# A change to a kernel

A Trainium2 kernel in Tile. Each change is traced through the code before it is run; then its result is given, and at the end why.

## The inputs

From the reference program:

~~~python
kernel_name = 'mk_sandwich_d2_jaxref_r8_917bb6'
~~~

The reference program's inputs, by name, type and shape:

~~~text
L0_attn_x: float32 [2, 1024, 256]
L0_attn_wq_codes: float32 [256, 2048]
L0_attn_wq_scales: float32 [8, 2048]
L0_attn_bq: float32 [2048]
L0_attn_wk_codes: float32 [256, 2048]
L0_attn_wk_scales: float32 [8, 2048]
L0_attn_bk: float32 [2048]
L0_attn_wv_codes: float32 [256, 2048]
L0_attn_wv_scales: float32 [8, 2048]
L0_attn_bv: float32 [2048]
L0_attn_wo_codes: float32 [2048, 256]
L0_attn_wo_scales: float32 [64, 256]
L0_attn_bo: float32 [256]
L0_ffn_gate_w: float32 [704, 256]
L0_ffn_up_w: float32 [704, 256]
L0_ffn_down_w: float32 [256, 704]
L0_ffn_gate_s: float32 [704]
L0_ffn_up_s: float32 [704]
L0_ffn_down_s: float32 [256]
L1_attn_w_attn: float32 [256, 768]
L1_attn_b_attn: float32 [768]
L1_attn_w_proj: float32 [256, 256]
L1_attn_b_proj: float32 [256]
L1_ffn_gate_w: float32 [16, 256]
L1_ffn_Wg: float32 [16, 256, 128]
L1_ffn_Wu: float32 [16, 256, 128]
L1_ffn_Wd: float32 [16, 128, 256]
L1_ffn_sWg: float32 [256, 256]
L1_ffn_sWu: float32 [256, 256]
L1_ffn_sWd: float32 [256, 256]
~~~

## The kernel

This version passes the check below. Parts that the changes do not touch are left out, as marked.

~~~python
import heapq
import math
from contextlib import ExitStack, nullcontext
import concourse.bass as bass
import concourse.tile as tile
from concourse import mybir
from concourse.masks import make_identity
F32 = mybir.dt.float32
F16 = mybir.dt.float16
BF16 = mybir.dt.bfloat16
I32 = mybir.dt.int32
AF = mybir.ActivationFunctionType
ALU = mybir.AluOpType
AX = mybir.AxisListType
PSUM = bass.MemoryType.PSUM
DRAM = bass.MemoryType.DRAM
P = 128
B, T, D = 2, 1024, 256
NT = T // P
H0, HD0 = 16, 128
# ... lines 21 to 25 left out
EPS = 1e-5
# ... lines 27 to 44 left out
PAD = 480
L1_LEAD = 7
SHIFT_LAG = 2
AV_LAG = 2
L0_DVE = ((0.0, 0.1), (0.0, 0.1), (0, 0.1))
HURRY = 75
LIST = False
# ... lines 52 to 57 stand in the diff
FFN1_AT = (246, 0.65)
QKV_AT = ((136, 160), 2.2)
L1_AT = (149, 173)
L1_RATE = (1.6, 1.5)
LAST = 6
EW_AT = (262, 253, 251, 256, 262, 259, 311, 295)
ED_AT = 292
R_AT = (255, 258, 258, 260)
MOE_AT = (291, 0.95)
X3_AT = (241, 247, 223, 249)
FIN_LAG = (2, 2, 2)
# ... lines 69 to 77 stand in the diff
WS1 = 16.0
SC1 = 0.5
WSM = 64.0
class Net:
    def __init__(self, tc, args, stop="x4"):
# ... lines 83 to 89 stand in the diff
        nc.vector.tensor_scalar(v, var, eps, None, op0=ALU.add)
        w = sp.tile([P, 2, NT], F32, name="rs_w")[:, :, :n]
        nc.vector.tensor_scalar(w[:, 1, :].bitcast(I32), v.bitcast(I32), -0.5, RS_START, op0=ALU.mult, op1=ALU.add)
        nc.vector.tensor_mul(w[:, 0, :], v, w[:, 1, :])
        h = sp.tile([P, NT], F32, name="rs_t")[:, :n]
# ... lines 95 to 101 stand in the diff
    def stats(self, src, n):
        nc, sp = self.nc, self.small
        mv = sp.tile([P, 4, 2], F32, name="ln_mv")
        for i in range(n):
            st = sp.tile([P, 6], F32, name="ln_st")
            nc.vector.bn_stats(st, src(i))
            nc.vector.bn_aggr(mv[:, i, :], st)
        r = self.rstd(mv[:, :n, 1], EPS, n)
        return mv, r
# ... lines 111 to 122 left out
    def rows(self, ap, t0, n):
        return ap[t0 * P : (t0 + n) * P, :].rearrange("(t p) d -> p t d", p=P)
    def ln_hl(self, x, xn):
        mv, r = self.stats(lambda i: x[:, i, :], 2)
        for j in range(2):
            self.nc.vector.tensor_scalar(xn[:, j, :], x[:, j, :], mv[:, j, 0:1], r[:, j : j + 1],
                                         op0=ALU.subtract, op1=ALU.mult)
        hl = self.work.tile([P, 4 * D], F16, name="ln_hl", bufs=2)
        self.split(hl, xn, self.nc.gpsimd)
        return hl
    def ln_T(self, layer, b, t0, hl):
        if t0 % 4 == 0:
            self.xT[layer, b, t0 // 4] = self.new_xT(layer, b, t0 // 4)
        self.stored.add(("T", layer, b, t0))
        return self.transpose(self.xT[layer, b, t0 // 4], t0 % 4, hl)
# ... lines 138 to 141 left out
    def ln_load(self, layer, b, t0):
        st = []
        def load():
            assert layer == 0 or (layer, b, t0) in self.stored
            x = self.new_y()
            with self.gate():
                self.nc.sync.dma_start(x, self.rows(self.x[layer, b, t0 // 4], t0 % 4, 2))
            st.append(x)
        def norm():
# ... lines 151 to 156 stand in the diff
            mv = self.small.tile([P, NT, 2], F32, name="ln_mv8", bufs=1)
            for i in range(NT):
                st = self.small.tile([P, 6], F32, name="ln_st")
                nc.vector.bn_stats(st, xs[i // 2][:, i % 2, :])
                nc.vector.bn_aggr(mv[:, i, :], st)
            r = self.rstd(mv[:, :, 1], EPS, NT)
            nb = self.small.tile([P, NT], F32, name="ln_nb", bufs=1)
            ready = nc.vector.scalar_tensor_tensor(nb, mv[:, :, 0], -1.0, r, op0=ALU.mult, op1=ALU.mult)
            for i in range(0, NT, 2):
# ... lines 166 to 168 left out
                for j in range(2):
                    if i < 6:
                        nc.vector.tensor_scalar(x[:, j, :], x[:, j, :], mv[:, i + j, 0:1], r[:, i + j : i + j + 1],
                                                op0=ALU.subtract, op1=ALU.mult)
# ... lines 173 to 175 left out
                hl = self.new_hl()[:, : 4 * D]
                self.split(hl, x, nc.gpsimd if i < 4 else nc.vector)
                self.mark = self.transpose(xT, i % 4, hl)
        return ready
    def new_xT(self, *key):
# ... lines 181 to 183 left out
        t = self.work.tile([P, 4, 4, P], F16, name="xa" if a else "xb", bufs=2)
        return t
    def split(self, hl, x, eng):
        hl = hl.rearrange("p (t a d) -> p t a d", t=2, a=2)
        self.nc.scalar.copy(hl[:, :, 0, :], x)
        eng.tensor_sub(hl[:, :, 1, :], x, hl[:, :, 0, :])
    def transpose(self, xT, i, hl):
        return self.nc.sync.dma_start_transpose(out=xT[:, i : i + 2, :, :].rearrange("p t f q -> p (t f) q"), in_=hl)
    def gate(self):
        return self.tc.issue_after(self.mark.ins) if self.mark else nullcontext()
    def new_y(self):
# ... lines 195 to 201 stand in the diff
        self.n_e1 += 1
        if self.n_e1 % 4 < 2:
            return self.e1x[:, self.n_e1 % 4]
        return self.work.tile([P, 2, 512], F32, name="e1", bufs=2)
    def new_e(self):
        return self.work.tile([P, T], F32, name="e", bufs=3)
    def new_hl(self):
        return self.work.tile([P, 2 * T], F16, name="hl", bufs=4)
    def ln_add(self, layer, b, t0, y):
        with self.tc.high_priority(offset=LN_HURRY):
            self._ln_add(layer, b, t0, y)
    def _ln_add(self, layer, b, t0, y):
# ... lines 214 to 216 left out
        with self.gate():
            nc.sync.dma_start(x, self.rows(self.x[layer, b, half], o, 2))
        mv, r = self.stats(lambda i: y[:, i, :], 2)
        for j in range(2):
            nc.vector.tensor_scalar(y[:, j, :], y[:, j, :], mv[:, j, 0:1], r[:, j : j + 1],
                                    op0=ALU.subtract, op1=ALU.mult)
        add = nc.vector if layer == 3 and b == 1 else nc.gpsimd
        add.tensor_add(y, y, x)
        if layer < 3:
            if o == 0:
                self.x[layer + 1, b, half] = self.dram.tile([4 * P, D], F32, name="x_d", bufs=12)
            hl = self.ln_hl(y, x) if layer < 2 or b == 1 else None
            def put():
                nc.sync.dma_start(self.rows(self.x[layer + 1, b, half], o, 2), y)
                self.stored.add((layer + 1, b, t0))
                if hl is not None:
                    self.ln_T(layer + 1, b, t0, hl)
            self.after(LN_LAG[b], put)
        else:
            nc.sync.dma_start(self.rows(self.out[b], t0, 2), y)
    def split_w(self, dst_hi, dst_lo, src, scale):
        nc = self.nc
        nc.scalar.activation(dst_hi, src, AF.Copy, scale=scale)
        nc.vector.scalar_tensor_tensor(dst_lo, src, scale, dst_hi, op0=ALU.mult, op1=ALU.subtract)
    def setup(self, ctx):
        nc, tc = self.nc, self.tc
        self.const = ctx.enter_context(tc.tile_pool(name="const", bufs=1))
        self.small = ctx.enter_context(tc.tile_pool(name="small", bufs=4))
        self.work = ctx.enter_context(tc.tile_pool(name="work", bufs=1))
        self.dram = ctx.enter_context(tc.tile_pool(name="dram", bufs=2, space=DRAM))
        self.pss = ctx.enter_context(tc.tile_pool(name="pss", bufs=2, space=PSUM))
        self.psa = ctx.enter_context(tc.tile_pool(name="psa", bufs=2, space=PSUM))
        self.psp = ctx.enter_context(tc.tile_pool(name="psp", bufs=2, space=PSUM))
        c = self.const
        c.tile([P, PAD // 4], F32, name="pad")
        self.ident_f = c.tile([P, P], F32, name="ident32")
        make_identity(nc, self.ident_f)
        self.zero = c.tile([P, 8 * 33], BF16, name="zero")
        nc.gpsimd.memset(self.zero, 0.0)
        self.xT = {}
        self.later = []
# ... lines 258 to 264 stand in the diff
        self.x0 = [self.new_y() for _ in range(3)] + [self.work.tile([P, 2, D], F32, name="xr", bufs=XR)]
        for i, x in enumerate(self.x0):
            self.nc.sync.dma_start(x, self.rows(self.x_in[0], 2 * i, 2))
        self.mark = None
    def presplit(self):
        nc = self.nc
        self.pre = {}
        todo = []
        for name, src, scale in (("wa", self.wa_in, WS1), ("eg", self.eg_in, WSM),
# ... lines 274 to 277 left out
            elif name == "eg":
                d = self.pre["ew"] = self.dram.tile([P, NE, 2, 2, D], F16, name="pre_ew", bufs=1)
            else:
                d = self.pre[name] = self.dram.tile([P, 2, n], F16, name="pre_" + name, bufs=1)
            for c in range(0, n, 512):
                def f(t, d=d, c=c, scale=scale, part=part):
                    hl = self.work.tile([P, 1024], F16, name="hl_w")
                    if part is None:
                        v = hl.rearrange("p (a f) -> p a f", a=2)
                        self.split_w(v[:, 0, :], v[:, 1, :], t, scale)
                        nc.sync.dma_start(d[:, :, c : c + 512], v)
                    else:
                        v = hl.rearrange("p (e a f) -> p e a f", e=2, a=2)
                        self.split_w(v[:, :, 0, :], v[:, :, 1, :], t.rearrange("p (e f) -> p e f", e=2), scale)
                        nc.sync.dma_start(d[:, c // D : c // D + 2, part, :, :].rearrange("p e a f -> p e (a f)"),
                                          hl.rearrange("p (e x) -> p e x", e=2))
                todo.append((src[:, c : c + 512], f))
        return self.staged(todo[:3]), self.staged(todo[3:])
    def staged(self, todo):
        prev = []
        def step(src, f):
            if len(prev) == 2 or (prev and f is None):
                t, g = prev.pop(0)
# ... lines 301 to 306 left out
    def l0_setup(self):
        nc, c = self.nc, self.const
        self.bqkv = c.tile([P, 3, H0], F32, name="bqkv")
        nc.sync.dma_start(self.bqkv, self.bqkv_in)
        nc.vector.tensor_scalar(self.bqkv[:, 0, :], self.bqkv[:, 0, :], SC0, None, op0=ALU.mult)
        self.bv16 = c.tile([P, 2, H0], F16, name="bv16")
# ... lines 313 to 327 left out
        ss = self.work.tile([32, H0 // 2, 256], F32, name="w_s", tag="PT", bufs=3)
        nc.sync.dma_start(ss, self.w_scales.rearrange("g r f -> r g f"))
        self.w_b = self.work.tile([32, H0 // 2, 256], BF16, name="w_b", tag="l1_q", bufs=L1Q_BUFS)
        nc.vector.tensor_copy(self.w_b, ss)
        self.wq, self.wo, self.wd = {}, {}, {}
# ... lines 333 to 342 left out
        nc.sync.dma_start(self.bp_row, self.bp.unsqueeze(0))
        return self.ffn_scales()
    def l0_dequant(self, dst, codes, sc, n):
        nc = self.nc
        ps = self.psa.tile([P, 512], F32, name="psy", bufs=1)
        for k in range(2):
# ... lines 349 to 354 stand in the diff
        cs = w.tile([P, 2, 4, 256], F32, name="w_c", bufs=2)
        sb = self.w_b[:, pair, :]
        nc.sync.dma_start(cs, self.w_codes[pair].rearrange("k p n f -> p k n f"))
        d = self.wd[pair] = self.dram.tile([P, 4, 512], BF16, name="w_d", bufs=8)
        def kqv(n):
            self.l0_dequant(t[:, n, :, :], cs[:, :, n, :], sb, n)
            if n == 2:
                with self.gate():
                    nc.sync.dma_start(d[:, 0:3, :], t.rearrange("p n k f -> p n (k f)"))
        def o():
            t = self.wo[0, pair] = w.tile([P, 2, D], BF16, name="wo", bufs=2)
            self.l0_dequant(t, cs[:, :, 3, :], sb, 3)
            with self.gate():
                nc.sync.dma_start(d[:, 3, :], t.rearrange("p k f -> p (k f)"))
        def bias():
            ps = self.psp.tile([P, 512], F32, name="psp")
# ... lines 371 to 382 left out
        t = self.wo[ps, pair] = self.work.tile([P, 2, D], BF16, name="wo", bufs=2)
# ... lines 384 to 386 left out
        d = self.dram.tile([1, D], F32, name="bo_d", bufs=1)
        nc.sync.dma_start(d, self.bo_row)
        nc.sync.dma_start(self.bo_bc, d.to_broadcast([P, D]))
    def l0_qk(self, st, which, c):
        nc = self.nc
        h = st["h"]
# ... lines 393 to 399 stand in the diff
                                 start=(kt == 0 and j == 0), stop=(kt == 1 and j == 1))
        if which == 0 and self.by_pool(2):
            self.scaled(dst[:, 0, sl], dst[:, 1, sl], ps, SC0, bias)
        elif which == 0:
            nc.scalar.activation(dst[:, 0, sl], ps, AF.Identity, scale=SC0, bias=bias)
            nc.vector.tensor_scalar(ps, ps, SC0, bias, op0=ALU.mult, op1=ALU.add)
# ... lines 406 to 408 left out
        else:
            nc.scalar.activation(dst[:, 0, sl], ps, AF.Identity, bias=bias)
            nc.vector.scalar_tensor_tensor(dst[:, 1, sl], ps, bias, dst[:, 0, sl],
                                           op0=ALU.add, op1=ALU.subtract)
        if which == 1 and c == 1 and st.get("keep"):
# ... lines 414 to 418 left out
    def scaled(self, hi, lo, ps, scale=None, bias=None):
# ... lines 420 to 423 left out
            self.nc.scalar.activation(t, ps, AF.Identity, bias=bias, scale=scale)
        if len(hi.shape) == 3:
            t = t.rearrange("p (t f) -> p t f", t=4)
        self.nc.scalar.copy(hi, t)
        self.nc.gpsimd.tensor_sub(lo, t, hi)
    def l0_v(self, st, t4):
# ... lines 430 to 436 stand in the diff
                    nc.tensor.matmul(ps[:, P * i : P * i + P],
                                     self.xT[0, st["b"], t4][:, i, 2 * j + kt, :],
                                     st["w"]()[:, 2, kt, (h % 2) * P : (h % 2) * P + P],
                                     start=(kt == 0 and j == 0), stop=(kt == 1 and j == 1))
        pv = ps.rearrange("p (t f) -> p t f", t=4)
        sl = slice(4 * t4, 4 * t4 + 4)
# ... lines 443 to 447 left out
        if t4 == 1 and st.get("keep"):
            self.kv_store(st, "v")
    def new_kv(self, which):
        return self.work.tile([P, 2, T], F16, name=which, bufs=2)
    def kv_store(self, st, which):
        d = self.kv[which, st["b"], st["h"]] = self.dram.tile([P, 2 * T], F16, name=which + "_d", bufs=H0)
        src = st[which] if which == "k" else st[which + "_t"]
        with self.gate():
            self.nc.sync.dma_start(d, src.rearrange("p a t -> p (a t)"))
    def kv_load(self, st, which):
        t = self.new_kv(which)
        with self.gate():
            self.nc.sync.dma_start(t.rearrange("p a t -> p (a t)"), self.kv[which, st["b"], st["h"]])
        self.set_kv(st, which, t)
    def set_kv(self, st, which, t):
        st[which] = t if which == "k" else t.rearrange("p a (t f) -> p a t f", t=8)
        st[which + "_t"] = t
    def l0_soft(self, st, qt):
        nc = self.nc
        q, k = st["q"], st["k"]
        ps = self.pss.tile([P, T], F32, name="pss")
# ... lines 469 to 474 left out
        with self.tc.high_priority(offset=HURRY):
            nm = self.small.tile([P, 1], F32, name="nm")
# ... lines 477 to 479 left out
    def numer(self, hl, e, hi_dve, lo_dve):
        nc = self.nc
        if hi_dve:
            nc.vector.tensor_copy(hl[:, 0, :], e)
        else:
            nc.scalar.copy(hl[:, 0, :], e)
        (nc.vector if lo_dve else nc.gpsimd).tensor_sub(hl[:, 1, :], e, hl[:, 0, :])
    def l0_split(self, st, qt, s):
        nc = self.nc
        e = st.pop(("e", qt))
        hl = self.new_hl().rearrange("p (a k) -> p a k", a=2)
        hi, lo = L0_DVE[min(s // 64, 2)]
        self.numer(hl, e, int((s + 1) * hi) > int(s * hi), int((s + 1) * lo) > int(s * lo))
        qq = (qt % 2) * P
        if qt % 2 == 0:
            st["PT"].append(self.work.tile([P, 16, 256], F16, name="PT", bufs=3))
        self.mark = nc.sync.dma_start_transpose(out=st["PT"][qt // 2][:, :, qq : qq + P], in_=hl.rearrange("p a k -> p (a k)"))
        if qt == 3:
            r = st["r"] = self.small.tile([P, 4], F32, name="r")
            nc.vector.reciprocal(r, st["sum"])
    def l0_av(self, st, a, part):
        nc = self.nc
        c, part = a // 2, a % 2 * 2 + part
        if c == 0 and part == 0:
            st["ps"] = self.psa.tile([P, 512], F32, name="psa", bufs=1)
        o = c * 256
        ps, PT, v = st["ps"][:, o : o + 256], st["PT"][c], st["v"]
# ... lines 507 to 510 left out
        if part == 3 and c == 1:
            OT = st["OT"] = self.work.tile([P, 2, 512], F16, name="OT", bufs=1)
            with self.tc.high_priority(offset=OT_HURRY):
                self.scaled(OT[:, 0, :], OT[:, 1, :], st["ps"], 1.0 / 16)
    def l0_out(self, st, t2):
        nc = self.nc
        OT, h = st["OT"], st["h"]
# ... lines 518 to 524 stand in the diff
                nc.tensor.matmul(ps[:, 256 * i : 256 * i + 256], OT[:, j, t * P : (t + 1) * P],
                                 self.wo[st["p"], h // 2][:, h % 2, :], start=(j == 0), stop=(j == 1))
        for i in range(2):
            t = 2 * t2 + i
            pv, ys = ps[:, 256 * i : 256 * i + 256], acc[:, t, :]
            r = st["r"][:, t : t + 1]
            if h == 0:
                nc.vector.tensor_scalar(ys, pv, r, None, op0=ALU.mult)
            else:
                nc.vector.scalar_tensor_tensor(ys, pv, r, ys, op0=ALU.mult, op1=ALU.add)
        if st["end"]:
            ys = acc[:, 2 * t2 : 2 * t2 + 2, :]
            y = self.new_y()
            nc.vector.scalar_tensor_tensor(y, ys, 16.0, self.bo_bc.unsqueeze(1).to_broadcast([P, 2, D]),
                                           op0=ALU.mult, op1=ALU.add)
            self.ln_add(0, st["b"], 4 * st["half"] + 2 * t2, y)
    def l0_attn(self, filler, between):
        heads, n, g0 = [], 256, H0 - LAST
        for b in range(B):
            for p, half, hs in ((2 * b, 0, range(g0)), (2 * b, 0, range(g0, H0)), (2 * b, 1, range(H0 - 2, H0)),
                                (2 * b + 1, 1, range(g0, H0 - 2))):
                for h in hs:
                    heads.append(dict(p=p, b=b, h=h, half=half, PT=[], end=False, keep=g0 <= h < H0 - 2,
                                      w=lambda p=p, h=h: self.wq[p, h // 2]))
                    if h < g0:
                        heads.append(dict(heads[-1], half=1, PT=[]))
                heads[-1]["end"] = p % 2 == 1 or (half == 0 and h == H0 - 1)
        jobs = {}
        def on(s, f):
            jobs.setdefault(s, []).append(f)
        def tiles(st, *names):
            for x in names:
                if x == "q":
                    st["q"] = self.work.tile([P, 2, 512], F16, name="q", bufs=2)
# ... lines 559 to 561 left out
        def weights(pair):
            with self.gate():
                deq[pair] = self.l0_weights(pair)
        def reload(ps, pair):
            with self.gate():
                self.l0_reload(ps, pair)
        def reload_o(ps, pair):
            with self.gate():
                self.l0_reload_o(ps, pair)
        for j, st in enumerate(heads):
            p, h, half, s = st["p"], st["h"], st["half"], 4 * j
            if p % 2 == 1:
                on(s - (5 if h == H0 - 3 else 2), lambda st=st: (tiles(st, "q"), self.l0_qk(st, 0, 1)))
                on(s - 4, lambda st=st: self.kv_load(st, "k"))
                on(s + 2, lambda st=st: self.kv_load(st, "v"))
            elif half == 0:
                on(s - 4, lambda st=st: (tiles(st, "k"), self.l0_qk(st, 1, 0)))
                on(s - 3, lambda st=st: self.l0_qk(st, 1, 1))
                on(s - 2, lambda st=st: (tiles(st, "q"), self.l0_qk(st, 0, 0)))
                on(s + 2, lambda st=st: (tiles(st, "v"), self.l0_v(st, 0)))
                on(s + 3, lambda st=st: self.l0_v(st, 1))
            else:
                first = heads[j - (1 if h < g0 else 2)]
                on(s - 2, lambda st=st, h0=first: (tiles(st, "q"), self.set_kv(st, "k", h0["k_t"]), self.l0_qk(st, 0, 1)))
                on(s + 3, lambda st=st, h0=first: self.set_kv(st, "v", h0["v_t"]))
            if h % 2 == 0 and (p % 2 or half == 0):
                g = h // 2
                if p == 0:
                    if g:
                        on(s - 8, lambda g=g: weights(g))
                    for k, dt in enumerate((-6, -5, -2, -1, 2)):
                        if g or k >= 3:
                            on(s + dt, lambda g=g, k=k: deq[g][k]())
                else:
                    on(s - 8, lambda p=p, g=g: reload(p, g))
                    on(s + 1, lambda p=p, g=g: reload_o(p, g))
        on(4 * next(j for j, st in enumerate(heads) if st["h"] == H0 - 2) + 4, self.l0_bias)
# ... lines 599 to 603 left out
        ps = self.psp.tile([P, 512], F32, name="psp")
# ... lines 605 to 607 left out
        for s in range(-4, n + 3 + L0_LAG + 4):
            if 0 <= s < n:
                st, qt = heads[s // 4], s % 4
                if qt == 0:
                    st["sum"] = self.small.tile([P, 4], F32, name="sum")
# ... lines 613 to 617 left out
            todo = jobs.pop(s, [])
            if out_todo:
                todo += [f for f in (out_todo.pop(0),) if f]
# ... lines 621 to 652 left out
    def ffn_scales(self):
# ... lines 654 to 661 left out
        def work():
            self.gh = c.tile([P, NI], F32, name="gh")
            self.gu = c.tile([P, NI], F32, name="gu")
            for rows, cols in ((P, slice(0, 5)), (64, slice(5, 6))):
                nc.vector.tensor_scalar(self.gh[:rows, cols], gs[:rows, cols], 0.5, None, op0=ALU.mult)
                nc.vector.scalar_tensor_tensor(self.gu[:rows, cols], gs[:rows, cols], 8.0, us[:rows, cols],
                                               op0=ALU.mult, op1=ALU.mult)
            nc.vector.tensor_scalar(self.ds_bc, self.ds_bc, 1.0 / 16, None, op0=ALU.mult)
        return work
    def ffn(self, b, half):
        nc, w = self.nc, self.work
        st = {}
        def gu(c, i):
            if b * half:
                if i % 3 == 0:
                    st["hs"] = w.tile([P, 3, 2, 256], F16, name="ff_hs", tag="hl", bufs=4)
                h = st["h", c, i] = st["hs"][:, i % 3, :, :]
            else:
                h = st["h", c, i] = w.tile([P, 2, 256], F16, name="ff_h", bufs=FF_H)
            rows = P if i < 5 else 64
            sl = slice(c * 2, c * 2 + 2)
            xT = self.get_xT(1, b, 4 * half + 2 * c, 2)
            isl = slice(i * P, i * P + rows)
            ps = self.new_ps()
            for o, wt in ((0, self.fg), (256, self.fu)):
                for kt in range(2):
                    for j in range(2):
                        nc.tensor.matmul(ps[:rows, o : o + 256], wt[:, kt, isl], xT[:, sl, 2 * j + kt, :],
                                         start=(kt == 0 and j == 0), stop=(kt == 1 and j == 1))
            pg, pu = ps[:rows, 0:256], ps[:rows, 256:512]
            th = w.tile([P, 256], F32, name="ff_t", bufs=M_T)[:rows]
            nc.scalar.activation(th, pg, AF.Tanh, scale=self.gh[:rows, i : i + 1])
            nc.vector.scalar_tensor_tensor(th, th, 1.0, pg, op0=ALU.add, op1=ALU.mult)
            nc.vector.scalar_tensor_tensor(th, pu, self.gu[:rows, i : i + 1], th, op0=ALU.mult, op1=ALU.mult)
# ... lines 696 to 702 stand in the diff
                    for j in range(2):
                        nc.tensor.matmul(ps[:, 256 * t : 256 * t + 256],
                                         st["h", c, i][:rows, j, t * P : (t + 1) * P], self.fd[:rows, i, :],
                                         start=(i == 0 and j == 0), stop=(i == NI - 1 and j == 1))
            pv = ps.rearrange("p (t f) -> p t f", t=2)
            y = self.new_y()
            nc.vector.tensor_mul(y, pv, self.ds_bc.unsqueeze(1).to_broadcast([P, 2, D]))
# ... lines 710 to 714 left out
    def l1_weights(self):
        nc, p, c = self.nc, self.work, self.const
        w = p.tile([P, 2 * 2 * 4 * D], F16, name="w16", tag="w_c", bufs=2)
# ... lines 718 to 723 left out
        nc.vector.tensor_scalar(bqk, bqk, SC1, None, op0=ALU.mult)
# ... lines 725 to 738 left out
    def l1_bias(self):
        nc, c = self.nc, self.const
        self.e1x = self.work.tile([P, 2, 2, 512], F32, name="e1x", tag="w_c", bufs=2)
        ps = self.psp.tile([P, 512], F32, name="psp")
# ... lines 743 to 748 left out
        self.bp_bc = c.tile([P, D], F32, name="bp_bc")
        nc.sync.dma_start(self.bp_bc, d.to_broadcast([P, D]))
    def l1_kd(self):
        nc = self.nc
        one = self.work.tile([8, 512], F16, name="l1_one", tag="y", bufs=3)
        nc.gpsimd.memset(one, MS)
        self.k_d1 = [self.dram.tile([2, 50, 4, 512], F16, name="l1_kd", bufs=4) for _ in range(4)]
# ... lines 756 to 775 stand in the diff
                for w, x in ((0, 0), (0, 1), (1, 0)):
                    nc.tensor.matmul(ps, self.wa16[:, w, kt, col : col + P], self.get_xT(2, b, 4 * c)[:, :, 2 * x + kt, :],
                                     start=(k == 0), stop=(k == 5))
                    k += 1
            bias = self.bqk[:, 2 * which + m : 2 * which + m + 1]
            self.scaled(sq[:, 0, :], sq[:, 1, :], ps, SC1 / WS1, bias)
            def store():
                for i, a in enumerate((0, 1, 0) if which == 0 else (0, 0, 1)):
                    nc.sync.dma_start(d[:, 16 * i : 16 * i + 16, :, :].rearrange("g r j t -> g (r j) t"), sq[:, a, :])
            def load():
                rows = 48 + 2 * which
                for g in range(2):
                    nc.sync.dma_start(st[n, c][64 * g : 64 * g + rows, :, :], d[g, 0:rows, :, :])
            todo = [store, load]
            def go():
                if todo:
                    todo.pop(0)()
            self.qk_todo += [go, go]
            self.after(QK_LAG[b][0], go)
            self.after(QK_LAG[b][1], go)
        def vv(t4):
# ... lines 797 to 803 stand in the diff
                    for x, w in ((0, 0), (0, 1), (1, 0)):
                        nc.tensor.matmul(ps[:, P * i : P * i + P], self.get_xT(2, b, 4 * t4)[:, i, 2 * x + kt, :],
                                         self.wa16[:, w, kt, 2 * D + m * P : 2 * D + m * P + P],
                                         start=(n == 0), stop=(n == 5))
                        n += 1
            pv = ps.rearrange("p (t h d) -> p t h d", t=4, h=8)
# ... lines 810 to 812 left out
        for c in range(2):
            todo += [lambda which=which, c=c: qk(which, c) for which in (1, 0)]
            todo.append(lambda c=c: vv(c))
        return todo, st
    def l1_attn(self, b, m, st, yT):
        nc, p = self.nc, self.work
        nms, live, acc, ot = {}, {}, {}, {}
        def peak(i, j0, c, nj):
# ... lines 821 to 833 left out
            with self.tc.high_priority(offset=HURRY):
                if t not in nms:
                    nms[t] = self.small.tile([P, 2, 2, 4, 2], F32, name="l1_nm", bufs=3)
                pv = ps.rearrange("p (g k) -> p g k", g=2)[:, :, : nj * w].rearrange("p g (j k) -> p g j k", j=nj)
                nc.vector.reduce_max(nms[t][:, i % 2, :, j0 : j0 + nj, c], pv, axis=AX.X)
        def shift(t):
            nm = nms.pop(t).rearrange("p i g j c -> p (i g) j c")
            with self.tc.high_priority(offset=HURRY):
                if t < 2:
                    mx = nm[:, :, :, 0]
                else:
                    mx = self.small.tile([P, 4, 4], F32, name="l1_mx", bufs=2)
                    nc.vector.tensor_max(mx, nm[:, :, :, 0], nm[:, :, :, 1])
                sh = self.small.tile([P, 4, 2, 4], F16, name="l1_sh", bufs=2)
                nc.vector.tensor_scalar(sh[:, :, 0, :], mx, -1.0 / MS, None, op0=ALU.mult)
                nc.vector.scalar_tensor_tensor(sh[:, :, 1, :], mx, -1.0 / MS, sh[:, :, 0, :], op0=ALU.mult, op1=ALU.subtract)
            self.after(SHIFT_LAG, lambda: shift_rows(t, sh))
        def shift_rows(t, sh):
            with self.tc.high_priority(offset=HURRY):
                pt = self.psp.tile([P, 512], F32, name="psp")
# ... lines 854 to 856 left out
                sT = self.small.tile([16, 256], F16, name="l1_sT", bufs=1)
                nc.scalar.copy(sT, pt[:16, :256])
            def put():
                for g in range(2):
                    nc.sync.dma_start(st["q", t // 2][64 * g + 48 : 64 * g + 50, :, (t % 2) * 256 : (t % 2 + 1) * 256],
                                      sT[8 * g : 8 * g + 8, :])
            self.after(0, put)
        def soft(t, j, r):
            ps = self.pss.tile([P, T], F32, name="pss")
            q0 = (t % 2) * 256
            for kb in (2 * r, 2 * r + 1):
                o = (kb % 2) * 256
                n = 128 if kb == 2 * t + 1 else 256
                for g in range(2):
                    rows = slice(64 * g, 64 * g + 50)
                    nc.tensor.matmul(ps[:, 512 * g + o : 512 * g + o + n],
                                     st["k", kb // 4][rows, j, (kb % 4) * P : (kb % 4 + 1) * P],
                                     st["q", t // 2][rows, j, q0 + 256 - n : q0 + 256],
                                     start=True, stop=(r < t), skip_group_check=True)
                for h in range(2 * (r == t)):
                    for g in range(2):
                        rows = slice(64 * g, 64 * g + 64)
                        nc.tensor.matmul(ps[:, 512 * g + o : 512 * g + o + P], self.mask2[rows, h, :], self.ident2[rows, h, :],
                                         start=False, stop=(h == 1), skip_group_check=True)
            w = 512 if r < t else 384
            with self.tc.high_priority(offset=HURRY):
                e = self.new_e1()
                nc.scalar.activation(e[:, :, :w], ps.rearrange("p (g k) -> p g k", g=2)[:, :, :w], AF.Exp)
            live[t, j, r] = e
# ... lines 886 to 891 stand in the diff
                o = (kb % 2) * 256
                n = 128 if kb == 2 * t + 1 else 256
                for d in range(2):
                    for g in range(2):
                        s = 2 * d + g
                        nc.tensor.matmul(acc[t][32 * s : 32 * s + 17, 256 - n :], st["v"][:, kb, 4 * g + j + d, :],
                                         es[d][:, g, o : o + n], start=False, stop=(kb == 2 * t + 1), skip_group_check=True)
# ... lines 899 to 904 stand in the diff
            os = [ot.pop((t, x)) for x in range(2)]
            pt = self.psp.tile([P, 512], F32, name="psp")
            for i in range(2):
                for x in range(2):
                    nc.tensor.transpose(pt[:, 256 * i + P * x : 256 * i + P * x + P], os[x][:, i * P : (i + 1) * P], self.ident_f)
            pv = pt.rearrange("p (i s d) -> p i s d", i=2, d=32)
            r = self.small.tile([P, 2, 8], F32, name="l1_r", bufs=2)
            nc.vector.reciprocal(r, pv[:, :, :, 16])
            y = p.tile([P, 2, 2, 4, 16], F32, name="l1_y", bufs=1)
            for i in range(2):
                nc.vector.tensor_mul(y[:, i, :, :, :].rearrange("p g j d -> p j g d"),
                                     pv[:, i, :, 0:16].rearrange("p (j g) d -> p j g d", g=2),
                                     r[:, i, :].rearrange("p (j g) -> p j g", g=2).unsqueeze(3).to_broadcast([P, 4, 2, 16]))
            self.after(FIN_LAG[1], lambda: cols(t, y))
        def cols(t, y):
            pt = self.psp.tile([P, 512], F32, name="psp")
# ... lines 921 to 924 left out
            if m == 1:
                self.after(FIN_LAG[2], lambda: self.l1_proj(b, t, [yT.pop((b, t, x)) for x in range(2)]))
        return peak, shift, soft, av
    def l1_proj(self, b, t, yT):
        nc = self.nc
        pp = self.psp.tile([P, 512], F32, name="psp")
# ... lines 931 to 934 left out
        y = self.new_y()
# ... lines 936 to 972 left out
    def moe_weights(self):
        nc, p = self.nc, self.small
        self.rg = p.tile([P, 2, 2, E], F16, name="rg", bufs=1)
# ... lines 976 to 978 left out
    def moe_load(self, e, n, tag, bufs):
        t = self.work.tile([P, n, 2, 2, 2, P], F16, name="ew", tag=tag, bufs=bufs)
        with self.gate():
# ... lines 982 to 992 left out
    def moe_load_down(self, e, n, tag, bufs):
        t = self.work.tile([P, 2, n, D], F16, name="ed", tag=tag, bufs=bufs)
        with self.gate():
# ... lines 996 to 998 left out
    def moe(self, b):
        nc = self.nc
        st = {}
        def start(c):
# ... lines 1003 to 1005 left out
            ps = self.psp.tile([P, 512], F32, name="psp")
# ... lines 1007 to 1013 left out
            sg = self.small.tile([P, 2, E], F32, name="sg", bufs=1)
            sgf = sg.rearrange("p t e -> p (t e)")
            nc.scalar.activation(sgf, ps[:, : 2 * E], AF.Tanh, scale=0.5 / WSM)
            nc.vector.tensor_scalar(sgf, sgf, 0.5, 0.5, op0=ALU.mult, op1=ALU.add)
            m8 = self.small.tile([P, 2, TOPK], F32, name="m8", bufs=1)
            rest = self.small.tile([P, 2, E], F32, name="rest", bufs=1)
# ... lines 1020 to 1024 left out
            s = self.small.tile([P, 2], F32, name="s8", bufs=1)
# ... lines 1026 to 1028 left out
            for t in range(2):
                nc.vector.tensor_scalar(sg[:, t, :], sg[:, t, :], s[:, t : t + 1], 2.5,
                                        op0=ALU.mult, op1=ALU.mult)
            st["sg", c] = sg
        def start2(c):
# ... lines 1034 to 1037 left out
            pt = self.psp.tile([P, 512], F32, name="psp")
# ... lines 1039 to 1044 left out
        def comb(c, g):
            start2(c)
            self.n_cb += 1
            tag, bufs = ("hl", 4) if b * 4 + c >= 2 and self.n_cb % 3 else ("acc", 2)
            cb = st["cb", c, g] = self.work.tile([P, 4, 256], F32, name="cb", tag=tag, bufs=bufs)
            nc.sync.dma_start(cb, st["d", c][4 * g : 4 * g + 4, :].unsqueeze(0).to_broadcast([P, 4, 256]))
        def unit(c, e):
            xT = self.get_xT(3, b, 2 * c, 2)
            sl = slice((c % 2) * 2, (c % 2) * 2 + 2)
            ps = self.new_ps()
# ... lines 1055 to 1063 left out
            h = self.work.tile([P, 2, 256], F16, name="m_h", tag="ff_h", bufs=FF_H)
            nc.scalar.activation(th, pg, AF.Tanh, scale=0.5 / WSM)
            nc.vector.scalar_tensor_tensor(th, th, 1.0, pg, op0=ALU.add, op1=ALU.mult)
            nc.vector.scalar_tensor_tensor(th, pu, 1.0 / 16, th, op0=ALU.mult, op1=ALU.mult)
# ... lines 1068 to 1077 left out
        def down(c, e):
            if e == 0:
                st["py", c] = self.psa.tile([P, 512], F32, name=("psa", "psy")[b * c == 3], bufs=1)
                for z in range(2):
                    nc.tensor.matmul(st["py", c][:, 256 * z : 256 * z + 256], self.zero[:, :P],
                                     self.zero[:, :256],
                                     start=(z == 0), stop=False, skip_group_check=True)
            py = st["py", c]
            h = st.pop(("h", c, e))
# ... lines 1087 to 1091 left out
            if e == NE - 1:
                y = self.new_y()
                nc.vector.tensor_scalar(y, py.rearrange("p (t f) -> p t f", t=2), 1.0 / (512 * WSM), None,
                                        op0=ALU.mult)
                self.ln_add(3, b, 2 * c, y)
        return dict(start=start, start2=start2, comb=comb, unit=unit, down=down)
# ... lines 1098 to 1123 left out
    def run(self):
        nc, tc = self.nc, self.tc
        with ExitStack() as ctx:
# ... lines 1127 to 1131 left out
            def at(s, fs, step=1.0):
                for n, f in enumerate(fs):
                    side.setdefault(int(s + n * step), []).append(f)
# ... lines 1135 to 1143 left out
            def l1_step(k=1):
                for _ in range(k):
# ... lines 1146 to 1149 left out
                    for m in range(2):
                        if n == 0:
# ... lines 1152 to 1155 left out
                            while self.qk_todo:
                                self.qk_todo.pop(0)()
# ... lines 1158 to 1161 left out
                            passes[b, m][k_](*x)
                for _ in range(max(k, 1)):
                    self.tick()
            pre = self.presplit()
            at(PRE[0], pre[0], PRE[1])
            later = []
            at(3, [lambda: later.append(self.small_loads())])
# ... lines 1169 to 1177 stand in the diff
                for k, f in zip((0, 0, 1), self.ln_load(3, 0, 2 * n)):
                    at(X3_AT[2 * n + k], [f])
            for g in range(2):
                at(FFN_AT[0][g], self.ffn(0, g), FFN_AT[1])
                at(QKV_AT[0][g], qkv[0, 0][3 * g : 3 * g + 3] + qkv[0, 1][3 * g : 3 * g + 3], QKV_AT[1])
            at(FFN1_AT[0], self.ffn(1, 0), FFN1_AT[1])
            moe = [self.moe(b) for b in range(B)]
            moe_step = self.moe_stream(moe)
            at(R_AT[0] - 6, [self.moe_weights])
            ew, ed = self.moe_loads()
            for n, f in enumerate(ew):
                at(EW_AT[n], [f])
            at(ED_AT, ed, 1)
            for c in range(2):
                at(R_AT[2 * c], [lambda c=c: moe[0]["start"](c)])
                at(R_AT[2 * c + 1], [lambda c=c: moe[0]["start2"](c)])
            at(MOE_AT[0], [moe_step] * 4, MOE_AT[1])
# ... lines 1195 to 1208 left out
            def filler(s):
                def gated(f):
                    with self.gate():
                        f()
                return [lambda f=f: gated(f) for f in side.pop(s, [])]
            self.l0_attn(filler, between)
            for s in sorted(side):
                for f in side.pop(s):
# ... lines 1217 to 1220 left out
            def on(t, fs, dt=0.0, cost=0.0):
                nonlocal n_ev
                for n, f in enumerate(fs):
                    heapq.heappush(due, (t + n * dt, n_ev, f, cost))
                    n_ev += 1
            t, l1_at, n_moe, routed = 0.0, 0.0, 4, 2
            gate = [0.0, None, None]
            x3, ffn = False, self.ffn(1, 1)
            on(C_FFN[0], ffn, C_FFN[1], 1.0)
            def put_qkv(n, t):
                fs = qkv[1, 0][3 * n : 3 * n + 3] + qkv[1, 1][3 * n : 3 * n + 3]
                on(t, fs + [lambda: gate.__setitem__(n + 1, 0.0)], C_QKV[2], 1.4)
            put_qkv(0, C_QKV[0])
            hi, more = False, n_moe
            def set_routed(n):
                nonlocal routed
                routed = n
            nxt = {1: 0}
            while True:
                if not x3 and (3, 0, 6) in self.stored:
                    x3 = True
# ... lines 1242 to 1248 stand in the diff
                           [lambda c=c: (moe[0]["start2"](c), set_routed(c + 1))])
                for c in range(4):
                    if nxt[1] == c and ("T", 3, 1, 2 * c) in self.stored:
                        nxt[1] = c + 1
                        on(t + C_ROUTE[2], [lambda c=c: moe[1]["start"](c)])
                        on(t + C_ROUTE[2] + C_ROUTE[3], [lambda c=c: (moe[1]["start2"](c), set_routed(c + 5))])
                if not hi and ("T", 2, 1, 6) in self.stored:
                    hi = True
                    put_qkv(1, t + C_QKV[1])
                for g in (1, 2):
                    if gate[g] == 0.0:
                        gate[g] = t + C_ST[g - 1]
# ... lines 1261 to 1264 left out
                self.l1_over = gate[1] is None or t < gate[1] or not (left or busy)
# ... lines 1266 to 1270 left out
                elif t >= l1_at and left and gate[g] is not None and t >= gate[g]:
# ... lines 1272 to 1274 left out
                elif t >= l1_at and busy and (not left or gate[g] is None or gate[g] > t + C_L1):
# ... lines 1276 to 1292 left out
def once(f):
    todo = [f]
    return lambda: todo and todo.pop()()
def _lay_out(a):
    import numpy as np
    d = {"x_in": a["L0_attn_x"]}
    def heads(n, rows):
        w = [np.asarray(a[f"L0_attn_{k}_{n}"]).reshape(rows, H0 // 2, 256).transpose(1, 0, 2) for k in ("wk", "wq", "wv")]
        return w + [np.asarray(a[f"L0_attn_wo_{n}"]).reshape(H0 // 2, rows, D)]
    d["w_codes"] = np.stack(heads("codes", D), 2).reshape(H0 // 2, 2, P, 4, 256)
    d["w_scales"] = np.concatenate(heads("scales", 8), 1)
    d["bo"] = a["L0_attn_bo"]
    d["bqkv_in"] = np.stack([np.asarray(a[f"L0_attn_{k}"]).reshape(H0, P) for k in ("bq", "bk", "bv")]).transpose(2, 0, 1)
# ... lines 1306 to 1309 left out
    def split(w):
        return np.asarray(w).reshape(2, P, -1).transpose(1, 0, 2).reshape(P, -1)
    order = np.arange(D).reshape(4, 4, HD1).transpose(0, 2, 1).reshape(-1)
    order = np.concatenate([order, D + order, np.arange(2 * D, 3 * D)])
    d["wa_in"], d["wp_in"] = split(np.asarray(a["L1_attn_w_attn"])[:, order]), split(a["L1_attn_w_proj"])
# ... lines 1315 to 1336 left out
~~~

## The check

Each version is built for the chip and then run in the instruction-level simulator with its race detector on. The run must end, and the outputs must be finite and agree with the reference within bounds. A version can fail by a data race, a semaphore race, a deadlock, NaN or inf, wrong values, a read of memory that it has not written, or a refusal by the build. The simulator fills memory that was never written with NaN and refuses most reads of bytes that still belong to an earlier tile. Tile gives a tile its slot at its first write; tiles of one tag take their slots in the order in which the code first writes them, while other ready work may be reordered; a deadlock over slots is found when the kernel is built. The race detector takes semaphore waits and drains, with what follows from them, as order. Queue order serves between TensorE's matmuls and transposes, except in the row-tile case below; on another engine it does not order a compute instruction's write after an earlier compute instruction's read, whatever the distance. It also counts as data races, when nothing orders them, two engines on one PSUM bank and 32-partition quadrant, reads included; two matmuls from different row tiles of one tiling mode into one bank and quadrant; and two Pool instructions in which different Q7 cores both read or both write the same 16 partitions, the cores being counted from each operand's start partition. A wait on an engine's compute instruction covers its earlier compute instructions. Most reads of SBUF or PSUM bytes last written under another tensor's name are refused, padding included.

## Change 1, to the kernel above

~~~diff
--- before.py
+++ after.py
@@ -52,6 +52,7 @@
 LN_HURRY = 580
 PRE = (12, 2.0, 24, 2.6)
 FFN_W = 102
+LN_A = 14
 LN_B = (101, 105, 103, 106, 115, 120, 117, 121)
 L1_W = (100, 104)
 FFN_AT = ((120, 144), 0.55)
@@ -69,9 +70,9 @@
 MOE_LAG = 6
 MUL_DVE = 0.5
 C_L1 = 3.2
-C_FFN = (18.21, 2.02)
+C_FFN = (18.21, 3.0)
 C_QKV = (6.0, 14.0, 3.4)
-C_ST = (18.0, 26.0)
+C_ST = (14.0, 20.0)
 C_X3 = 13.09
 C_ROUTE = (9.53, 8.0, 30.0, 12.0)
 C_COST = (1.9, 1.2)
@@ -83,7 +84,7 @@
         self.tc, self.nc = tc, tc.nc
         self.__dict__.update(args)
         self.stop = stop
-    def rstd(self, var, eps, w):
+    def rstd(self, var, eps, w, keep=None):
         nc, sp = self.nc, self.small
         n = var.shape[-1]
         v = sp.tile([P, NT], F32, name="rs_v")[:, :n]
@@ -95,7 +96,7 @@
         nc.vector.scalar_tensor_tensor(h, w[:, 0, :], -1.0, w[:, 1, :], op0=ALU.mult, op1=ALU.mult)
         nc.vector.scalar_tensor_tensor(w, h.unsqueeze(1).to_broadcast([P, 2, n]), RS_NEWTON, w, op0=ALU.add, op1=ALU.mult)
         nc.vector.tensor_mul(h, w[:, 0, :], w[:, 1, :])
-        y = sp.tile([P, NT], F32, name="rs_y")[:, :n]
+        y = sp.tile([P, NT], F32, name=keep or "rs_y", **(dict(bufs=1) if keep else {}))[:, :n]
         nc.vector.scalar_tensor_tensor(y, h, -10.0 / 3.0 * RS_S**2, h, op0=ALU.add, op1=ALU.mult)
         nc.vector.scalar_tensor_tensor(y, y, 5.0 * RS_S**4, w[:, 1, :], op0=ALU.add, op1=ALU.mult)
         return y
@@ -151,6 +152,34 @@
             x = st.pop()
             st.append(self.ln_hl(x, x))
         return [load, norm, lambda: self.ln_T(layer, b, t0, st.pop())]
+    def ln_ahead(self):
+        nc, st = self.nc, {}
+        def load(n):
+            st[n] = self.new_y()
+            with self.gate():
+                nc.sync.dma_start(st[n], self.rows(self.x[0, 1, n // 2], 2 * n % 4, 2))
+        def sums(n):
+            if n == 0:
+                st["mv"] = self.small.tile([P, NT, 2], F32, name="ln_mv8", bufs=1)
+            x = st.pop(n)
+            for i in range(2):
+                t = self.small.tile([P, 6], F32, name="ln_st")
+                nc.vector.bn_stats(t, x[:, i, :])
+                nc.vector.bn_aggr(st["mv"][:, 2 * n + i, :], t)
+            if n == 3:
+                st["r"] = self.rstd(st["mv"][:, :, 1], EPS, NT, "rs_y8")
+        def norm(n):
+            x = st.pop(n)
+            for j in range(2):
+                i = 2 * n + j
+                nc.vector.tensor_scalar(x[:, j, :], x[:, j, :], st["mv"][:, i, 0:1], st["r"][:, i : i + 1],
+                                        op0=ALU.subtract, op1=ALU.mult)
+            hl = st["hl", n] = self.work.tile([P, 4 * D], F16, name="ln_hl", bufs=2)
+            self.split(hl, x, nc.gpsimd)
+        def put(n):
+            self.ln_T(0, 1, 2 * n, st.pop(("hl", n)))
+        return ([(lambda n=n: load(n), lambda n=n: sums(n)) for n in range(4)],
+                [(lambda n=n: load(n), lambda n=n: norm(n), lambda n=n: put(n)) for n in range(4)])
     def ln_start(self, xs):
         nc = self.nc
         with self.tc.high_priority():
@@ -195,7 +224,9 @@
         return self.work.tile([P, 2, D], F32, name="y", bufs=3)
     def new_ps(self):
         self.n_ps += 1
-        if self.l1_over and self.n_ps % 2:
+        if self.psy_free and self.n_ps % 3 == 0:
+            return self.psa.tile([P, 512], F32, name="psy", bufs=1)
+        if self.l1_over and self.n_ps % 3 == 1 + self.n_ps % 2:
             return self.pss.tile([P, T], F32, name="pss")[:, :512]
         return self.psp.tile([P, 512], F32, name="psp")
     def new_e1(self):
@@ -258,7 +289,8 @@
         self.count = {}
         self.n_e1 = 0
         self.n_cb = self.n_ps = 0
-        self.l1_over = False
+        self.l1_over = self.psy_free = False
+        self.n_deq = self.n_lo = 0
         self.qk_todo = []
         self.stored = set()
         self.x = {(0, b, h): self.x_in[b, 512 * h : 512 * h + 512, :] for b in range(B) for h in range(2)}
@@ -349,6 +381,8 @@
             nc.tensor.matmul(ps[:, 256 * k : 256 * k + 256], self.sel[:, n, k * P : (k + 1) * P],
                              sc, start=True, stop=True)
         nc.vector.tensor_mul(dst, codes, ps.rearrange("p (k f) -> p k f", k=2))
+        self.n_deq += 1
+        self.psy_free = self.n_deq == 2 * H0
     def l0_weights(self, pair):
         nc, w = self.nc, self.work
         t = self.wq[0, pair] = w.tile([P, 3, 2, 256], BF16, name="wr", bufs=2)
@@ -393,7 +427,7 @@
         w, hs = st["w"], slice((h % 2) * P, (h % 2) * P + P)
         bias = self.bqkv[:, which, h : h + 1]
         dst, sl = (st["q"], slice(0, 512)) if which == 0 else (st["k"], slice(c * 512, c * 512 + 512))
-        ps = self.psp.tile([P, 512], F32, name="psp")
+        ps = self.new_ps()
         for kt in range(2):
             for j in range(2):
                 nc.tensor.matmul(ps, w()[:, 1 - which, kt, hs], self.xT[0, st["b"], c][:, :, 2 * j + kt, :],
@@ -430,7 +464,7 @@
         nc = self.nc
         h = st["h"]
         v = st["v"]
-        ps = self.psp.tile([P, 512], F32, name="psp")
+        ps = self.new_ps()
         for i in range(4):
             for kt in range(2):
                 for j in range(2):
@@ -518,7 +552,7 @@
         if h == 0 and t2 == 0:
             self.l0_y[st["half"]] = self.work.tile([P, 4, D], F32, name="acc", bufs=2)
         acc = self.l0_y[st["half"]]
-        ps = self.psp.tile([P, 512], F32, name="psp")
+        ps = self.new_ps()
         for i in range(2):
             t = 2 * t2 + i
             for j in range(2):
@@ -696,7 +730,7 @@
             nc.scalar.copy(h[:rows, 0, :], th)
             nc.gpsimd.tensor_sub(h[:rows, 1, :], th, h[:rows, 0, :])
         def down(c):
-            ps = self.psp.tile([P, 512], F32, name="psp")
+            ps = self.new_ps()
             for t in range(2):
                 for i in range(NI):
                     rows = P if i < 5 else 64
@@ -756,20 +790,27 @@
         for d in self.k_d1:
             for g in range(2):
                 nc.sync.dma_start(d[g, 48:50, :, :].rearrange("r j t -> (r j) t"), one)
-        self.n_kd = 0
+        self.n_kd = self.n_sq = 0
     def l1_qkv(self, b, m):
         nc, p = self.nc, self.work
         st = {}
         def qk(which, c):
             n = "qk"[which]
-            sq = p.tile([P, 2, 512], F16, name="l1_sq", tag=("hl_w", "e")[b], bufs=(1, 3)[b])
+            if b:
+                if which == 1:
+                    st["sq", c] = p.tile([P, 2, 2, 512], F16, name="l1_sqs", tag="e", bufs=3)
+                sq = st["sq", c][:, which, :, :]
+            else:
+                self.n_sq += 1
+                tag, bufs = (("hl_w", 1), ("st", 2), ("st", 2))[self.n_sq % 3]
+                sq = p.tile([P, 2, 512], F16, name="l1_sq", tag=tag, bufs=bufs)
             st[n, c] = p.tile([P, 4, 512], F16, name="l1_" + n, bufs=(L1Q_BUFS, 4)[which])
             if which == 1:
                 d = self.k_d1[self.n_kd % 4]
                 self.n_kd += 1
             else:
                 d = self.dram.tile([2, 50, 4, 512], F16, name="l1_qd", bufs=4)
-            ps = self.psp.tile([P, 512], F32, name="psp")
+            ps = self.new_ps()
             col = which * D + m * P
             k = 0
             for kt in range(2):
@@ -797,7 +838,7 @@
             if t4 == 0:
                 st["v"] = p.tile([P, 8, 8, 17], F32, name="v1", bufs=2)
                 nc.gpsimd.memset(st["v"][:, :, :, 16:17], 1.0)
-            ps = self.psp.tile([P, 512], F32, name="psp")
+            ps = self.new_ps()
             for i in range(4):
                 n = 0
                 for kt in range(2):
@@ -886,6 +927,7 @@
         def av(t, j, r):
             es = [live.pop((t, j + d, r)) for d in range(2)]
             if r == 0:
+                self.psy_free = False
                 acc[t] = self.psa.tile([P, 512], F32, name="psy", bufs=1)[:, :256]
                 nc.tensor.matmul(acc[t], self.zero[:, :P], self.zero[:, :256], start=True, stop=False, skip_group_check=True)
             for kb in (2 * r, 2 * r + 1):
@@ -899,6 +941,8 @@
             if r == t:
                 o = ot[t, j // 2] = p.tile([P, 256], F32, name="l1_o", bufs=2)
                 nc.scalar.copy(o, acc.pop(t))
+                self.n_lo += 1
+                self.psy_free = self.n_lo == 16
                 if j == 2:
                     self.after(FIN_LAG[0], lambda: rows(t))
         def rows(t):
@@ -1169,9 +1213,12 @@
             at(FFN_W - 4, [lambda: later[0]()])
             at(FFN_W, self.ffn_weights(), 1)
             at(PRE[2], pre[1], PRE[3])
+            ahead = self.ln_ahead()
             for n in range(4):
-                for k, f in zip((0, 0, 1), self.ln_load(0, 1, 2 * n)):
-                    at(LN_B[2 * n + k], [f])
+                for s, f in zip((LN_A + 5 * n, LN_A + 5 * n + 2), ahead[0][n]):
+                    at(s, [f])
+                for s, f in zip((LN_B[2 * n] - 1, LN_B[2 * n], LN_B[2 * n + 1]), ahead[1][n]):
+                    at(s, [f])
             at(L1_W[0], [self.l1_weights])
             at(L1_W[1], [self.l1_bias, self.l1_kd])
             for n in range(2):
@@ -1242,7 +1289,7 @@
                     for n in (2, 3):
                         load, norm, put = self.ln_load(3, 0, 2 * n)
                         on(t + C_X3 - 10.0 + 2 * n, [load])
-                        on(t + C_X3 - 4.0 + 2 * n, [norm, put], 1.0)
+                        on(t + C_X3 - 1.0 + 2 * n, [norm, put], 1.0)
                     for c in (2, 3):
                         on(t + C_X3 + C_ROUTE[0] + 2 * (c - 1), [lambda c=c: moe[0]["start"](c)])
                         on(t + C_X3 + C_ROUTE[0] + 2 * (c - 1) + C_ROUTE[1],
~~~

### Trace

1. Hunks in order.
- Constants: `LN_A = 14` is new; `C_FFN`, `C_ST` move emission times.
- `rstd(..., keep=None)`: with `keep`, the result goes to its own tag `rs_y8`, bufs 1, 32 bytes per partition in `small`.
- `ln_ahead`: tags `y`, `ln_mv8`, `ln_st`, `rs_y8`, `ln_hl`; it replaces `ln_load(0, 1, ...)`.
- `new_ps`: may return a `psy` tile (1 bank, bufs 1) or a `pss` half, by `n_ps`.
- `setup`: `psy_free`, `n_deq`, `n_lo`.
- `l0_dequant`: counts, sets `psy_free`.
- `l0_qk`, `l0_v`, `l0_out`, ffn `down`, L1 `qk` and `vv`: `psp` becomes `new_ps()`.
- `l1_qkv`: `sq` takes tags `hl_w`/`st` for b=0, and one 4 KiB `l1_sqs` per c in tag `e` for b=1.
- `av`: clears and sets `psy_free`.
- `run`: `ln_ahead` scheduled; the x3 norm is 3.0 later.

2. `keep`. `y = sp.tile([P, NT], F32, name=keep or "rs_y", ...)[:, :n]` is written whole by the two following vector operations before use. With n = 8 the slice is full. Growth is 32 bytes; the full total cannot be formed from what is printed. The parameter `w` is overwritten as before.

3. `ln_ahead` statistics. n=0: load at 14, sums at 16; n=1: 19, 21; n=2: 24, 26; n=3: 29, 31. `self.rows(self.x[0, 1, n // 2], 2 * n % 4, 2)` gives offsets 0, 2, 0, 2 in halves 0, 0, 1, 1: 1024 rows covered. Sums write `mv[:, 2n+i, :]`, so columns 0..7 are all filled when n=3 calls `rstd` on `[:, :, 1]`. `ln_mv8` has one slot, previously used by `ln_start`. Could `ln_start` read its copy after the new first write? All its uses stand inside its own body, and the tile's release waits for all accessors. The other statistics use `ln_mv`, not `ln_mv8`, so `mv` survives to step 117. Likewise `rs_y8` has one writer. That closes it.

4. `ln_ahead` second phase. n=0: load 100, norm 101, put 105; n=1: 102, 103, 106; n=2: 114, 115, 120; n=3: 116, 117, 121. `st[n]` was popped by `sums`, set again by `load`, popped by `norm`, so no key is missing. `norm` works in place on the whole `x`, then `split` writes both halves of `ln_hl`; `put` transposes it. The norm and put steps equal the old ones, so `ln_hl` (2 slots) rotates as before. Does the earlier load tie up tag `y` (3 slots)? At most one such tile is loaded and not yet normed at a time; the `l1_one` tile at 104 comes after norm 103. The last put at 121 precedes batch 1's first use: batch 0's list is 20+6 entries, then 2 and 4 for the second half's remaining heads, 32 in all, so batch 1 begins at s = 128 and its first `l0_qk` at 124.

5. `psy` during layer 0. Each pair calls `l0_dequant` three times in `kqv` and once in `o`: 4 × 8 = 32 = `2 * H0`. The last pair is head 14, entry 24, s = 96, with `o` at 98. So `psy_free` turns true after the last dequant and no dequant tile is opened afterwards. First trips with `n_ps % 3 == 0` then take psy. Each caller writes its bank by `start=True` matmuls before reading. In `l0_out` the second group's start clears the bits of the first, but that group has already finished, and the Trainium skill's PSUM page says only bits are cleared, not data.

6. `psy` against L1 `av`. Question: can a `new_ps` psy tile be requested while an accumulator is open, which with one slot would block on itself? At `r == 0`, `self.psy_free = False` precedes the allocation; it can become true only at `r == t`, after `nc.scalar.copy(o, acc.pop(t))`. For t = 0 both occur in one call, in that order. Per (b, m) there are 4 t values times j in {0, 2} = 8 closes; 16 is both m of batch 0. Then batch 1's first av clears the flag; at 32 the equality is false, so it stays false. Only one accumulator can be open, since psy already had one slot.

7. `psy` against MoE `down`. Only `b * c == 3` takes psy, that is b=1, c=3. It needs x of layer 3, batch 1, hence all batch-1 avs, so `n_lo` is 32 and the flag false. No `psy` tile of `new_ps` can fall inside that long accumulation.

8. PSUM hazards in the new callers. GpSimd must not read PSUM: `scaled` evacuates by ACT into `t`, and the Pool subtract reads `t`. Readers of one bank by ACT and DVE in `l0_qk` belong to one tile, so the bank-level dependencies order them. The Trainium skill's PSUM page makes read against read on a bank a collision too, and the same serialisation covers it. Row tiles: dequant uses 32 rows, av full rows, and successive psy tiles are separated by an evacuation the next tile waits for. The `pss` branch, `n_ps % 3 == 1 + n_ps % 2`, hits n mod 6 in {4, 5}; `[:, :512]` is one whole bank, legal for a 512-column fp32 output.

9. `sq` for batch 0. `n_sq` = 1, 2 give `st`, 3 gives `hl_w`, then repeat. Size is 2 × 512 × 2 = 2048 bytes, as `hl_w` at 1024 × 2. The tile owning tag `st` is presumably in `staged`, whose body is left out, so its size and bufs are unread. Danger: `staged` keeps up to two loaded tiles, and an `l1_sq` written between load and use would wait on a later reader. `pre[1]` starts at 24 with step 2.6, and qkv starts at 136, room for about 43 steps. The chunk count depends on NE, not printed; this stays a small open risk. Otherwise three slots for one relax the old rotation.

10. `sq` for batch 1. `todo` has `which in (1, 0)`, so `if which == 1` creates `st["sq", c]` before which = 0 reads the key. Size 2 × 2 × 512 × 2 = 4096 = T × 4, the size of `e`. The two halves are disjoint; each is written by `scaled` before its `store`. Per group two tiles (m = 0, 1) are held in 3 slots, where four were needed before. The later group's tiles need the stores of the earlier group's tiles, which were queued long before by `after` and `qk_todo`. `n_sq` is set in `l1_kd` at 104, before 136.

11. Timing constants. `C_ST` 14 and 20 let L1 start earlier, but `gate` opens only after all six qkv calls are emitted. Would the `load` of k and q still be pending? `while self.qk_todo` flushes at n == 0, and `QK_LAG` ticks handle the rest; the lines deciding group 2 are left out. X3: n=2 norm at C_X3+3, put +4; n=3 at +5, +6; `start(c)` comes at +11.53 and +13.53, so it still follows the puts. `C_FFN` spacing moves events whose successors wait on `stored`.

12. Weighing. The riskiest new access is the one-slot `psy` tile from `new_ps` beside the L1 accumulator; `self.psy_free = False` before the av allocation closes it. Residual risks are the unseen `st` tile and the earlier L1 start, both possible only. The forecast is a pass.

Verdict before the run: it passes the check (chance of passing: 83 in 100).

### Result

The version deadlocked.

~~~text
DeadlockException: Deadlock detected!
Tile v1_16002 (needed by I-16003, InstMemset from kernel.py::840) is waiting for a slot of tag 'v1' (without tag= or offset=, a tile's tag is its name) of pool 'work' (bufs=2); all of that tag's slots are held by v1_7337, v1_7792.
Tile wo_4740 (needed by I-4744, InstTensorTensor from kernel.py::383) is waiting for a slot of tag 'wo' (without tag= or offset=, a tile's tag is its name) of pool 'work' (bufs=2); all of that tag's slots are held by wo_3847, wo_4296.
Tile psy_4752 (needed by I-4753, InstMatmult from kernel.py::559) is waiting for a slot of tag 'psy' (without tag= or offset=, a tile's tag is its name) of pool 'psa' (bufs=1); all of that tag's slots are held by psy_4741.
If the tiles on a line above must be live at the same time, raise bufs= for their tag or give some of them another tag.
  line 1380, in kernel: with tile.TileContext(nc, schedule_with_timeline_sim=True) as tc:
~~~

## Trying a fix

The `wo` and `psy` lines form a cycle. I-4744 is the `tensor_mul` of `l0_dequant`: it reads psy_4741 and writes wo_4740, whose slots wo_3847 and wo_4296 hold. Line 559 is the matmul of `l0_out`, which wants psy_4752. Pair 7 dequantises `o` at step 98; there `self.n_deq == 2 * H0` sets `psy_free` at emission, though that multiply still waits for readers of an older `wo`. The `l0_out` emitted next takes `psy` and is likely the reader, or precedes it, for pair 5. The v1_16002 memset at line 840 needs no earlier data, so its wait on batch 0 looks like a consequence. A repair must keep `psy` from every `l0_out` of an older pair. The first `l0_out` of head `H0 - 2` follows them all, so the flag belongs there.

~~~diff
--- before.py
+++ after.py
@@ -291,5 +291,5 @@
         self.n_cb = self.n_ps = 0
         self.l1_over = self.psy_free = False
-        self.n_deq = self.n_lo = 0
+        self.n_lo = 0
         self.qk_todo = []
         self.stored = set()
@@ -382,6 +382,4 @@
                              sc, start=True, stop=True)
         nc.vector.tensor_mul(dst, codes, ps.rearrange("p (k f) -> p k f", k=2))
-        self.n_deq += 1
-        self.psy_free = self.n_deq == 2 * H0
     def l0_weights(self, pair):
         nc, w = self.nc, self.work
@@ -553,4 +551,6 @@
             self.l0_y[st["half"]] = self.work.tile([P, 4, D], F32, name="acc", bufs=2)
         acc = self.l0_y[st["half"]]
+        if st["p"] == 0 and h == H0 - 2:
+            self.psy_free = True
         ps = self.new_ps()
         for i in range(2):
~~~

All readers of the `wo` tiles of pairs 5 and 6 are now emitted with `psp` before any caller can take `psy`, so the last dequant can finish. No tile is added and no space total moves. The first L1 `av` should still come later and clear the flag. Open are a `vv` of batch 1 emitted before that `av`, which could hold `psy` while waiting for `v1`, and the unread size of tag `st`. Both look less likely than a pass. Chance of passing: 77 in 100.

The patched version passed the check.

The run confirms that the build no longer deadlocks and the check passes; the patched version was not run on a chip. The patch cures the fault and gives up only `psy` loans before head `H0 - 2`'s first `l0_out`. "at step 98" guesses at a left-out list: the offsets also allow 95. "must keep" is too strong: a third slot for `wo` would also break this cycle, if the space allows it. That the first `l0_out` of head `H0 - 2` "follows them all" rests on the lines that issue `l0_out`, which are left out.

## Why change 1 failed

The deciding rule is Tile's slot release, as the message reports it: a slot is free only when the last access to the tile in it is done, whenever the next tile's code is emitted. Before the change `l0_out` drew from `psp`, so a dequant could wait in `psy` for a `wo` slot without stopping the output matmuls that free that slot.

On a chip. The build stops while the instructions are being ordered, so no program exists and nothing reaches a chip.

The trace in hindsight. Step 5 went wrong. Its sentence "no dequant tile is opened afterwards" is true, but it took a flag set at emission to mean an empty bank, and then looked only at the writes before the reads and the written-bits. It never asked what the last open `psy` tile waits for. The print shows it: `o()` allocates `wo` with `bufs=2`, then `l0_dequant` writes it from `psy`, while `l0_out` both reads `self.wo` and asks `new_ps`.

Step 8 even stated the edge, "an evacuation the next tile waits for", and used it only for order. Step 6 asked the self-blocking question for L1 accumulators alone, so step 12 ranked the wrong `psy` access as riskiest.

Step 5's time 98 for `o` is unproven. If the functions are returned in the order in which they are defined, `kqv` three times, `o`, `bias`, then `o` falls at 96 - 1 = 95, but the returned list is left out. Steps 4 and 10 also place the work of `l1_kd` at 104; `at(L1_W[1], [self.l1_bias, self.l1_kd])` with the default step 1.0 puts it at 105, which does not alter their conclusions.

To carry over. When a consumer is moved onto a tag whose slots can all be held, list what the current holders need before they can be released; if each of them needs a slot that only the consumer, or work that waits for it, can release, they block each other. A flag set when an instruction is emitted does not show that the slot is free.
